# A change to a kernel

A Trainium2 kernel in raw Bass. Each change is traced through the code before it is run; then its result is given, and at the end why.

## The inputs

From the reference program:

~~~python
kernel_name = 'mk_seq_postln_d2_jaxref_r4_341c7e'
~~~

The reference program's inputs, by name, type and shape:

~~~text
L0_attn_x: float32 [4, 512, 512]
L0_attn_qk_w: float32 [512, 512]
L0_attn_vg_w: float32 [1024, 512]
L0_attn_o_w: float32 [512, 512]
L0_attn_a_w: float32 [16, 512]
L0_attn_b_w: float32 [16, 512]
L0_attn_b_bias: float32 [16]
L0_attn_beta_bias: float32 [16]
L0_attn_A_log: float32 [16]
L0_attn_dt_bias: float32 [16]
L0_attn_q_conv_w: float32 [256, 1, 4]
L0_attn_k_conv_w: float32 [256, 1, 4]
L0_attn_v_conv_w: float32 [512, 1, 4]
L0_ffn_gate_weight: float32 [8, 512]
L0_ffn_gate_up_weights: float32 [8, 704, 512]
L0_ffn_down_weights: float32 [8, 512, 352]
L0_ffn_shared_gate_up: float32 [1408, 512]
L0_ffn_shared_down: float32 [512, 704]
L1_attn_in_proj_w: float32 [2048, 512]
L1_attn_conv_w: float32 [1024, 4]
L1_attn_conv_b: float32 [1024]
L1_attn_x_proj_w: float32 [160, 1024]
L1_attn_dt_proj_w: float32 [1024, 128]
L1_attn_dt_proj_b: float32 [1024]
L1_attn_A_log: float32 [1024, 16]
L1_attn_D: float32 [1024]
L1_attn_out_proj_w: float32 [512, 1024]
L1_ffn_W_up: float32 [2048, 512]
L1_ffn_W_gate: float32 [2048, 512]
L1_ffn_W_down: float32 [512, 2048]
~~~

## The kernel

This version passes the check below. Parts that the changes do not touch are left out, as marked.

~~~python
from contextlib import ExitStack
import numpy as np
import concourse.bass as bass
from concourse import mybir
F32 = mybir.dt.float32
F32R = mybir.dt.float32r
BF16 = mybir.dt.bfloat16
U32 = mybir.dt.uint32
ALU = mybir.AluOpType
ACT = mybir.ActivationFunctionType
AX_X = mybir.AxisListType.X
ds = bass.ds
P = 128
B, T, D = 4, 512, 512
KT = D // P
NTOK = B * T
H, DK, DV = 16, 16, 32
# ... lines 18 to 22 left out
NQKV = 8
# ... lines 24 to 26 left out
GUW = 2 * D + P
# ... lines 28 to 34 left out
WALL = WGU + 3 * D
DI, NS, DTR = 1024, 16, 128
NDT = DI // P
# ... lines 38 to 41 left out
EPS_RMS = float(np.finfo(np.float32).eps)
# ... lines 43 to 46 left out
    def link(self, ins):
        self.n += 1
        ins.then_inc(self.sem, 1)
        self.eng.wait_ge(self.sem, self.base + self.n)
def build(nc, a, out):
    ctx = ExitStack()
    with ctx:
        def sb(name, shape, dt=F32):
            return ctx.enter_context(nc.sbuf_tensor(name, shape, dt))
# ... lines 56 to 68 left out
        guh = [rview(at, 2 * D) for at in (37888, 38912, 33024, 34048)]
        gul = [rview(at, 2 * D) for at in (39936, 40960, 35072, 36096)]
        dnh = [rview(at, D) for at in (41984, 42496, 37120, 37632)]
        dnl = [rview(at, D) for at in (43008, 43520, 38144, 42496)]
# ... lines 73 to 88 left out
        ar = sb("arena", [P, 47104])
# ... lines 90 to 104 left out
        vtok = view(28672 + 6144, 2048, "p (t c) -> p t c", t=KT)
        EX = 36864
        acc = view(EX, 1024, "p (s t) -> p s t", s=2)
        qks = view(EX + 1024, 2048, "p (c t) -> p c t", c=4)
        sq = view(EX + 3072, 2048, "p (c t) -> p c t", c=4)
        gst = view(EX + 5120, 2048, "p (c t) -> p c t", c=4)
        vst = view(EX + 7168, 2048, "p (c t) -> p c t", c=4)
        rows = view(EX + 9216, 1024, "p (s t) -> p s t", s=2)
        PM = view(EX + 6144, 4096, "p (j l i) -> p j l i", j=CH, l=2 * TL)
        PT = view(12288, 4096, "p (j l i) -> p j l i", j=CH, l=2 * TL)
        ptmp = view(16384, 3600)
        KQX = view(EX, 4096, "p (s l w m) -> p s l w m", s=2, l=TL, w=2)
        KX, QX = KQX[:, :, :, 0], KQX[:, :, :, 1]
        TX = view(EX + 4096, 2048, "p (s l m) -> p s l m", s=2, l=TL)
        AX_ = view(EX + 6144, 2048, "p (s l m) -> p s l m", s=2, l=TL)
        KDX = view(EX + 8192, 2048, "p (s l m) -> p s l m", s=2, l=TL)
        tmpA = sb("tmpA", [P, 4, 512])
        dec = sb("dec", [P, 4, TL * NCH])
        bcol, nbg, gC, dcol = (dec[:, i].rearrange("p (l c) -> p l c", l=TL) for i in range(4))
        tA = tmpA[:].rearrange("p a t -> p (a t)")
        S = tA[:, 0:512].rearrange("p (s l v) -> p s l v", s=2, l=TL)
        R = tA[:, 512:1024].rearrange("p (s l v) -> p s l v", s=2, l=TL)
        Vn = tA[:, 1024:1536].rearrange("p (s l v) -> p s l v", s=2, l=TL)
        kst = tA[:, 1536:1792].rearrange("p (g m) -> p g m", g=HG)
        small = sb("small", [P, 64])
        cst = sb("cst", [P, a["cst"].shape[1]])
        c0 = [0]
        def const(n):
            c0[0] += n
            return cst[:, c0[0] - n:c0[0]]
        ident = const(P)
        selk = const(2 * 32).rearrange("p (c h) -> p c h", c=2)
        selkT = const(2 * P).rearrange("p (c m) -> p c m", c=2)
        bones = const(P)
        delta = const(T)
        smask = const(T)
        bmask = const(8)
        dl16 = const(CH * CH).rearrange("p (j i) -> p j i", j=CH)
# ... lines 143 to 149 stand in the diff
        malog = const(NDT * NS).rearrange("p (c n) -> p c n", c=NDT)
        epsc = sb("epsc", [P, 4])
        onesd = sb("onesd", [P, P])
        r_ix = sb("r_ix", [P, 4, 8], U32)
        dtb2 = sb("dtb2", [P, NDT])
# ... lines 155 to 161 stand in the diff
        w_exp = scratch("w_exp", (E, P, WGU))
        x_scr = scratch("x_scr", (NBLK * BLK, D))
        o_scr = scratch("o_scr", (NBLK * BLK, D))
        o_fm = scratch("o_fm", (B, H * DV, T))
        m_scr = scratch("m_scr", (P, TL * T))
        t_scr = scratch("t_scr", (P, TL * T))
        names = """consts xload wload conv_mm first_ok conv_ok qs_ok g_mm g_free g_out vt_out ab_mm gt_mm gt_a gt_d
        gt_row sq_ok nrm_mm std_ok rinv_ok bc_mm bc_used ab_used dch ach pch ini kx_ok g1_mm g_ev m_out
        m_in t_out t_in v_in pt_ok kx2_ok qx_ok tx_ok ax_ok kt_mm kdx_ok ks_mm r_ok tr_mm vn_ok st_mm
        s_ok o_mm o_ok osq_ok ostd_ok og_ok ms_mm kst_ok kst_mm xl_in on2 orv y_mm x_ok zr_out rl_out mk_ok sc_out gt_in0 gt_in1 ln_mean ln_c
        ln_c2 ln_sq ln_var ln_std ln_done out_done dvx lg_mm rt_d rt_a f_du f_g f_u
        f_s f_act xw_in cw_used c_mm c_first c_ok c_sil xp_mm xd_ok bc_out dt_mm dt_ok
        sp_a sp_d sp_f du_ok out_mm res_ok da_ok db_ok sc hc_ok red_mm ys_ok y_ok z_mm z_ok f_gh f_gs
        f_dh f_ds f_hh f_hl xh_ok xl_ok tw_in th_ok tl_ok ab_ok sum_mm sc_ok tq_ok t_g t_u t_s
        t_up t_act t_dn ach2 dch2 dch3""".split()
        names += [f"f_gin{i}" for i in range(4)] + [f"f_din{i}" for i in range(4)] + ["cw_in0", "cw_in1"] + [f"bc_in{q}" for q in range(2)]
        names += [f"o_out{b}" for b in range(B)] + ["ol_in0", "ol_in1"]
        s = {n: sem(n) for n in names}
        base = {}
        def renew(new, old, at):
            s[new], base[new] = s[old], at
        def wait(eng, name, n):
            eng.wait_ge(s[name], base[name] + n)
        for new, old, at in (
                ("xt_mm", "conv_mm", NQKV * B), ("xt_ok", "first_ok", NQKV * B), ("rk_mm", "gt_mm", B), ("sl_ok", "gt_row", B),
                ("rk_ini", "sq_ok", B), ("sh_mm", "nrm_mm", B), ("sx_ok", "std_ok", B), ("wh_ok", "rinv_ok", B),
                ("wl_ok", "bc_mm", 4 * B), ("bx_mm", "g_mm", 8 * B), ("bxh_ok", "ab_mm", 2 * B), ("bxl_ok", "gt_a", 2 * B),
                ("bg_mm", "gt_d", 2 * B), ("bu_mm", "qs_ok", NQKV * B), ("bs_ok", "kx_ok", NCH), ("ba_ok", "kx2_ok", NCH),
                ("bt_mm", "qx_ok", NCH), ("bah_ok", "tx_ok", NCH), ("bal_ok", "ax_ok", NCH), ("bd_mm", "ks_mm", NCH),
                ("bo_ok", "r_ok", 2 + NCH), ("cm_a", "tr_mm", NCH), ("cm_ok", "vn_ok", NCH), ("pad_ok", "st_mm", NCH), ("ct_mm", "kst_ok", NCH),
                ("cx_ok", "kst_mm", NCH),
                ("w_in0", "m_in", 256), ("w_in1", "t_out", 128), ("xr_in0", "xload", 64),
                ("xr_in1", "wload", 48), ("oo_out0", "g_out", 64), ("oo_out1", "vt_out", 64)):
            renew(new, old, at)
        lnsq = tmpA[:]
        lnstd = dec[:, 0:2].rearrange("p a t -> p (a t)")
        lnrs = dec[:, 2:4].rearrange("p a t -> p (a t)")
        ot = view(37888, 4096, "p (s k t) -> p s k t", s=2, k=KT)
# ... lines 200 to 203 left out
        gu = [view(at, 2 * D) for at in (25856, 26880, 27904, 28928, 29952, 30976)]
        dn = [view(at, D) for at in (29952, 30464, 30976, 31488, 32000, 32512)]
# ... lines 206 to 233 left out
        eid_i = sb("eid_i", [P, NBLK], U32)
# ... lines 235 to 246 left out
        spe = tmpA[:].rearrange("p c t -> p (c t)")
# ... lines 248 to 279 left out
        def root_act(act, q):
            act.wait_ge(s["ln_var"], q + 1)
            nc.scalar.activation(lnstd, psum[:, 7], ACT.Sqrt, bias=epsc[:, 1:2]).then_inc(s["ln_std"], 1)
# ... lines 283 to 285 left out
        def center_dve(dve, q):
            v = nc.vector
            xb = x[:, :, (q % B) * T:(q % B + 1) * T]
            dve.wait_ge(s["ln_mean"], q + 1)
            v.tensor_tensor(xb, xb, psum[:, 7].unsqueeze(1).broadcast_to([P, KT, T]), ALU.subtract).then_inc(s["ln_c"], 1)
# ... lines 291 to 296 left out
        def apply_scale_dve(dve, q):
            xb = x[:, :, (q % B) * T:(q % B + 1) * T]
            dve.wait_ge(s["ln_c2"], q + 1)
            nc.vector.tensor_tensor(xb, xb, lnrs.unsqueeze(1).broadcast_to([P, KT, T]), ALU.mult).then_inc(s["ln_done"], 1)
# ... lines 301 to 303 left out
        def mean_pe(pe, q):
            mm = nc.tensor.matmul
            pe.wait_ge(s["x_ok"], q + 1)
            xb = x[:, :, (q % B) * T:(q % B + 1) * T]
            for k in range(KT):
                ins = mm(psum[:, 7], onesd[:], xb[:, k], start=(k == 0), stop=(k == KT - 1))
# ... lines 310 to 317 left out
        def prepare_sync(sp, part):
            if part < 3:
                for k in range(8 * part, min(8 * part + 8, NBLK)):
                    sp.dma_start(x_scr[BLK * k:BLK * k + BLK].rearrange("(p r) c -> p r c", p=P),
                                 LT[:, 3].unsqueeze(1).broadcast_to([P, 2, D])).then_inc(s["zr_out"], 16)
            for e in range(2 * part, 2 * part + 2):
                f = FE * e
                while f < FE * (e + 1):
                    n = min(P - f % P, FE * (e + 1) - f)
                    to = w_exp[e].rearrange("p (q f) -> p q f", f=FE)[:, :, f - FE * e:f - FE * e + n]
                    at = a["gu0"][f // P][:, 0:2 * D].rearrange("p (q m) -> p q m", m=P)[:, :, f % P:f % P + n]
# ... lines 329 to 332 left out
        def moe_sync(sp):
            def shared(n):
# ... lines 335 to 337 left out
                elif n >= back:
                    sp.wait_ge(s["f_gs"], n - back + 1)
                sp.dma_start(gu[slot(n)], a["gu0"][EC + i][:, 0:2 * D]).then_inc(s[f"f_gin{u}"], 16)
# ... lines 341 to 343 left out
            def weights(k):
# ... lines 345 to 349 left out
                sp.dma_start(wraw[u][:, WGU:WGU + 2 * D].rearrange("p (j d) -> p j d", j=2),
                             dn_exp[ds(e, 1), 0:2 * P].rearrange("o (j p) d -> p (o j) d", p=P)).then_inc(s[f"w_in{u}"], 16)
                sp.dma_start(wraw[u][0:FT, WGU + 2 * D:WALL],
# ... lines 353 to 385 left out
        UN = 4 * NS
# ... lines 387 to 399 left out
        def scan_sync(sp):
# ... lines 401 to 412 left out
            def fill_bc(k):
                if k >= RING:
                    sp.wait_ge(s["hc_ok"], k - RING + 1)
                rows = bc_scr[k // UN].rearrange("(w n) t -> n w t", w=2)[unit(k % UN)[1]]
                sp.dma_start(BC[:, k % RING], rows.partition_broadcast(P)).then_inc(bc_in[k % RING][0], 16)
# ... lines 418 to 455 left out
        def moe_pool(pool):
# ... lines 457 to 459 left out
            for t in range(NT):
                wait(pool, "xt_ok", t + 1)
                for i in range(2):
                    at = bass.IndirectOffsetOnAxis(ap=slot_i[:, i * NT + t:i * NT + t + 1], axis=0)
# ... lines 464 to 466 left out
            def fetch(b):
                for t in range(4):
                    for i in range(2):
                        c = i * NT + 4 * b + t
                        at = bass.IndirectOffsetOnAxis(ap=slot_i[:, c:c + 1], axis=0)
# ... lines 472 to 510 left out
        def route_exp(act, b):
            act.wait_ge(s["rt_d"], b + 1)
            nc.scalar.activation(r_e, r_e, ACT.Exp).then_inc(s["rt_a"], 1)
        def moe_act(act):
            cp = nc.scalar.copy
            def silu(n):
# ... lines 517 to 519 left out
                nc.scalar.activation(hs[pair(n)], psum[:, 4], ACT.Silu).then_inc(s["f_s"], 1)
# ... lines 521 to 549 left out
            def silu_b(h):
# ... lines 551 to 553 left out
                nc.scalar.activation(hsil[:, h % 2], psum[:, G_BANK[h % 2], 0:FE], ACT.Silu).then_inc(s["bs_ok"], 1)
# ... lines 555 to 565 left out
            def scale_rows(i):
# ... lines 567 to 570 left out
                for w, o in ((0, ytk[:, t]), (1, G[b][:, t, 1])):
                    nc.scalar.activation(o, G[b][:, t, w], ACT.Identity, scale=wtop[:, w, i:i + 1]).then_inc(s["cm_a"], 1)
# ... lines 573 to 616 left out
        def scan_act(act):
            act.sem_inc(s["dt_ok"], 2)
            ch = Chain(act, s["ach2"])
            ch.link(nc.scalar.activation(negA2[:], malog.rearrange("p c n -> p (c n)"), ACT.Exp))
            ch.link(nc.scalar.mul(negA2[:], negA2[:], -1.0))
            ch.link(nc.scalar.mul(dtb2[:], mamc[:, :, 5], 2.0))
            def first_tap(b, c):
# ... lines 624 to 628 left out
                nc.scalar.activation(cacc[:, c % 2], psum[:, 4 + c % 2], ACT.Identity, scale=mamc[:, c, 3:4],
                                     bias=mamc[:, c, 4:5]).then_inc(s["c_first"], 1)
            def silu(b, c):
# ... lines 632 to 634 left out
                nc.scalar.activation(xs[:, b % 2, c], cacc[:, c % 2], ACT.Silu).then_inc(s["c_sil"], 1)
# ... lines 636 to 643 left out
            def dt_in(b, c0):
                for c in (c0, c0 + 1):
# ... lines 646 to 648 left out
                    nc.scalar.activation(dt[:, b % 2, c], psum[:, 4 + c % 2], ACT.Identity, bias=dtb2[:, c:c + 1]).then_inc(s["dt_ok"], 1)
            def exp_half(b, h):
# ... lines 651 to 653 left out
                ch.link(nc.scalar.activation(spe, dt[:, b % 2, 4 * h:4 * h + 4].rearrange("p c t -> p (c t)"), ACT.Abs))
                nc.scalar.activation(spe, spe, ACT.Exp, scale=-1.0).then_inc(s["sp_a"], 1)
            def log_half(b, h):
                act.wait_ge(s["sp_d"], 2 * b + h + 1)
                nc.scalar.activation(spu, spu, ACT.Ln).then_inc(s["sp_a"], 1)
            def decays(b, i):
# ... lines 660 to 662 left out
                for t in range(2):
# ... lines 664 to 666 left out
                    nc.scalar.activation(psum[:, 2 + t], dt[:, b % 2, j + t], ACT.Exp, scale=negA2[:, at:at + 1]).then_inc(s["da_ok"], 1)
# ... lines 668 to 733 left out
        def ternary_act(act):
# ... lines 735 to 737 left out
            for w in range(3):
                for h in range(4):
                    m = tgu[h][:, :, w] if w < 2 else tdn[h // 2][:, 4 * (h % 2):4 * (h % 2) + 4]
                    nc.scalar.activation(tg, m, ACT.Abs, accum_out=tsc[:, 4 * w + h:4 * w + h + 1]).then_inc(s["ab_ok"], 1)
# ... lines 742 to 744 left out
            def evac(n, u):
                act.wait_ge(s["t_act"], n + 1)
                act.wait_ge(s["t_g"], n + 1)
                nc.scalar.activation(ts[:, u % 2], psum[:, 4], ACT.Silu, scale=tsc[:, 15:16]).then_inc(s["t_s"], 1)
                act.wait_ge(s["t_u"], n + 1)
                nc.scalar.activation(tu[:, u % 2], psum[:, 5], ACT.Identity, scale=tsc[:, 16:17]).then_inc(s["t_up"], 1)
# ... lines 751 to 787 left out
        def slots_dve(dve, ch):
# ... lines 789 to 796 left out
            ch.link(v.tensor_scalar(tot_e, of_tile, float(D), None, ALU.mult))
# ... lines 798 to 820 left out
        def residual_only(dve, q):
            xb = x[:, :, (q % B) * T:(q % B + 1) * T]
            dve.wait_ge(s["y_mm"], q + 1)
            nc.vector.tensor_tensor(xb, xb, psum[:, 0:4], ALU.add).then_inc(s["x_ok"], 1)
        def moe_dve(dve, ch):
# ... lines 826 to 856 left out
            def add_shared(b):
                xb = x[:, :, b * T:(b + 1) * T]
# ... lines 859 to 861 left out
                v.tensor_tensor(xb, xb, psum[:, 0:4], ALU.add).then_inc(s["sx_ok" if b < B - 1 else "x_ok"], 1)
# ... lines 863 to 948 left out
        def residual_dve(dve, q):
            xb = x[:, :, (q % B) * T:(q % B + 1) * T]
            dve.wait_ge(s["y_mm"], q + 1)
            nc.vector.tensor_tensor(xb, xb, psum[:, 0:4], ALU.add).then_inc(s["x_ok"], 1)
            dve.wait_ge(s["x_ok"], q + 1)
            ln_dve(dve, q)
        def scan_dve(dve):
# ... lines 956 to 959 left out
            def conv(b, c):
                dve.wait_ge(s["c_first"], NDT * b + c + 1)
                o, ps = cacc[:, c % 2], psum[:, 4 + c % 2]
                for j in (1, 2, 3):
                    ins = v.scalar_tensor_tensor(out=o[:, j:], in0=ps[:, 0:T - j], scalar=mamc[:, c, 3 - j:4 - j],
# ... lines 965 to 996 left out
            def gate(b, c):
                xc, yc = xs[:, b % 2, c], dt[:, b % 2, c]
                dve.wait_ge(s["ys_ok"], NDT * b + c + 1)
                v.scalar_tensor_tensor(out=yc, in0=xc, scalar=mamd[:, c:c + 1], in1=yc, op0=ALU.mult,
# ... lines 1001 to 1004 left out
            def residual_tile(b, m):
                xb = x[:, m, b * T:(b + 1) * T]
# ... lines 1007 to 1010 left out
                v.tensor_tensor(xb, xb, psum[:, OUT_BANK[m]], ALU.add).then_inc(s["res_ok" if m < 3 else "x_ok"], 1)
# ... lines 1012 to 1060 left out
        def ternary_dve(dve):
# ... lines 1062 to 1066 left out
            ch.link(v.tensor_scalar(mean, mean, D / (F1 * D), EPS_T, ALU.mult, ALU.add))
# ... lines 1068 to 1092 left out
            def residual(b):
                q = 3 * B + b
                xb = x[:, :, b * T:(b + 1) * T]
                dve.wait_ge(s["y_mm"], q + 1)
                v.scalar_tensor_tensor(out=xb, in0=psum[:, 0:4], scalar=tsc[:, 17:18], in1=xb, op0=ALU.mult,
# ... lines 1098 to 1138 left out
        piece = ((P, 0, WGU // 2), (P, WGU // 2, WGU), (P, WGU, WGU + 2 * D), (FT, WGU + 2 * D, WALL))
        def moe_pe(pe):
# ... lines 1141 to 1177 left out
            def tile_in(t):
# ... lines 1179 to 1185 left out
                for k in range(KT):
                    ins = tr(psum[:, 7, k * P:(k + 1) * P], x[:, k, t * P:(t + 1) * P], ident)
# ... lines 1188 to 1195 left out
            def tokens_t(h):
# ... lines 1197 to 1203 left out
                for k in range(KT):
                    ins = tr(psum[:, 6, k * P:(k + 1) * P], xr[:, u, r, k * P:(k + 1) * P], ident)
                ins.then_inc(s["bx_mm"], 1)
            def gate_or_up_b(h, w):
# ... lines 1208 to 1214 left out
                elif h == 1:
# ... lines 1216 to 1226 left out
            def act_t(h):
# ... lines 1228 to 1233 left out
                for j in range(3):
                    ins = tr(psum[:, 7, j * P:(j + 1) * P], hact[:, h % 2, j * P:(j + 1) * P], ident)
                ins.then_inc(s["bt_mm"], 1)
            def down_b(h):
# ... lines 1238 to 1244 left out
                for j in range(3):
                    p, c, m = (P, P, FT)[j], WGU + D * j, slice(j * P, (j + 1) * P)
                    o, wh, wl = psum[:, 2 + h % 2], whi[u][0:p, c:c + D], wlo[u][0:p, c:c + D]
# ... lines 1248 to 1251 left out
            def combine_t(i):
# ... lines 1253 to 1258 left out
                for k in range(KT):
                    ins = tr(psum[:, 6, k * P:(k + 1) * P], ytk[:, t, k * P:(k + 1) * P], ident)
# ... lines 1261 to 1302 left out
        def scan_pe(pe):
            mm = nc.tensor.matmul
            pe.wait_ge(s["xw_in"], 32)
            def proj(kind, b, c, bank, done):
                n = slot_of(kind, b) + c // 2
                pe.wait_ge(s[f"cw_in{n % 2}"], 16 * (n // 2 + 1))
                for k in range(KT):
                    at = ((c % 2) * KT + k) * P
                    ins = mm(psum[:, bank], cw[:, n % 2, at:at + P], x[:, k, b * T:(b + 1) * T], start=(k == 0), stop=(k == KT - 1))
                ins.then_inc(s[done], 1)
                if c % 2:
                    pe.wait_ge(s[done], NDT * b + c + 1)
                    pe.sem_inc(s["cw_used"], 1)
            def x_tile(b, c):
# ... lines 1317 to 1325 left out
                proj("x", b, c, 4 + c % 2, "c_mm")
# ... lines 1327 to 1352 left out
            def sums(b, i):
# ... lines 1354 to 1357 left out
                for t in range(2):
                    ins = mm(psum[:, t], ident, dB[:, k % 4, t], start=(n == 0), stop=(n == NS - 1))
                ins.then_inc(s["red_mm"], 1)
            def z_tile(b, c):
# ... lines 1362 to 1365 left out
                proj("z", b, c, 4 + c % 2, "z_mm")
# ... lines 1367 to 1474 left out
        def _(sp):
# ... lines 1476 to 1481 left out
            for b in range(B):
                prepare_sync(sp, b)
                sp.wait_ge(s["g_free"], 2 + 8 * b + 4)
                sp.dma_start(g_scr[b], gst.rearrange("p c t -> p (c t)")).then_inc(s["g_out"], 16)
                sp.wait_ge(s["g_free"], 2 + 8 * b + 8)
                sp.dma_start(v_tok[b].rearrange("(t p) c -> p t c", p=P), vtok).then_inc(s["vt_out"], 16)
            sp.wait_ge(s["vt_out"], 16 * B)
            for hg in range(HG):
                for h in range(8):
                    c = (hg * 8 + h) * DV
                    sp.dma_start(V16[16 * h:16 * h + 16, hg],
# ... lines 1493 to 1517 left out
        def _(pool):
# ... lines 1519 to 1522 left out
            nc.gpsimd.memset(onesd[:], 1.0 / D).then_inc(s["ini"], 1)
            nc.gpsimd.memset(LT[:, 3], 0.0).then_inc(s["ini"], 1)
            pool.wait_ge(s["consts"], 16)
            pool.wait_ge(s["bc_used"], 4 + 4 * B)
            pool.wait_ge(s["qs_ok"], NQKV * B)
            pool.wait_ge(s["g_out"], 16 * B)
            pool.wait_ge(s["vt_out"], 16 * B)
            def expand(dst, src, i, done):
                nc.gpsimd.tensor_tensor(dst.rearrange("p l (h j) -> p l h j", h=8),
                                        src[:, :, ds(i * CH, CH)].unsqueeze(2).broadcast_to([P, TL, 8, CH]),
                                        bmask.unsqueeze(1).unsqueeze(3).broadcast_to([P, TL, 8, CH]),
                                        ALU.mult).then_inc(done, 1)
            with pool.Fori(0, NCH // 2) as half:
                for u in range(2):
                    c = 2 * half
                    pool.wait_ge(s["g1_mm"], c + u + 1)
                    expand(KX[:, u], KQ[:, 0], c + u, s["kx_ok"])
            pool.wait_ge(s["g1_mm"], 2 + NCH)
            with pool.Fori(0, NCH // 2) as half:
                for u in range(2):
                    c = 2 * half
                    pool.wait_ge(s["kt_mm"], c + u + 1)
                    pool.wait_ge(s["r_ok"], c + u + 2)
                    expand(KX[:, u], KQ[:, 0], c + u, s["kx2_ok"])
                    pool.wait_ge(s["o_mm"], c + u + 1)
                    expand(QX[:, u], QT, c + u, s["qx_ok"])
            for b in range(B):
                u = b % 2
                pool.wait_ge(s[f"ol_in{u}"], 32 * (b // 2 + 1))
                if b == 1:
                    route_consts_pool(pool)
                nc.gpsimd.tensor_tensor(gl[:, u], gl[:, u], ot[:, u], ALU.mult).then_inc(s["og_ok"], 1)
            moe_pool(pool)
            scan_pool(pool)
            ternary_pool(pool)
        @block.scalar
        def _(act):
            ch = Chain(act, s["ach"])
            act.wait_ge(s["ini"], 4)
            act.sem_inc(s["o_ok"], 2)
            act.wait_ge(s["consts"], 16)
# ... lines 1564 to 1571 stand in the diff
                    if c < NQKV:
# ... lines 1573 to 1592 stand in the diff
                        act.wait_ge(s["conv_ok"], 2 + NQKV * b + c)
                        dst = qks[:, c - 1] if c <= 4 else vst[:, c - 5]
                        nc.scalar.activation(dst, acc[:, (c - 1) % 2], ACT.Silu).then_inc(s["qs_ok"], 1)
# ... lines 1596 to 1618 stand in the diff
                    act.wait_ge(s["ks_mm"], c + u + 1)
                    nc.scalar.copy(kst, psum[:, u, 0:HG * P].rearrange("p (g m) -> p g m", g=HG)).then_inc(s["kst_ok"], 1)
                    act.wait_ge(s["tr_mm"], c + u + 1)
                    nc.scalar.copy(Vn[:, u], psum[:, 6, 256:512].rearrange("p (l v) -> p l v", l=TL)).then_inc(s["vn_ok"], 1)
            def o_square(b):
                act.wait_ge(s[f"ol_in{b % 2}"], 32 * (b // 2 + 1))
                if b:
                    act.wait_ge(s["ms_mm"], 4 * b)
                nc.scalar.activation(osq, ot[:, b % 2], ACT.Square).then_inc(s["osq_ok"], 1)
            def o_root(b):
                if b:
                    act.wait_ge(s["on2"], 4 * b)
                for j in range(4):
                    act.wait_ge(s["ms_mm"], 4 * b + j + 1)
                    nc.scalar.activation(ostd[:, j], psum[:, 4 + j % 2], ACT.Sqrt, bias=epsc[:, 2:3]).then_inc(s["ostd_ok"], 1)
            o_square(0)
            o_root(0)
            for b in range(B):
                if b + 1 < B:
                    o_square(b + 1)
                    o_root(b + 1)
                if b:
                    route_exp(act, b - 1)
                square_act(act, b)
                root_act(act, b)
            route_exp(act, B - 1)
            moe_act(act)
            scan_act(act)
            ternary_act(act)
        @block.vector
        def _(dve):
            ch = Chain(dve, s["dch"])
            v = nc.vector
            gt = [gst[0:H, i] for i in range(4)]
            dve.wait_ge(s["consts"], 16)
            dve.sem_inc(s["conv_ok"], 2)
            dve.sem_inc(s["tl_ok"], 2)
            dve.sem_inc(s["bc_used"], 4)
            dve.sem_inc(s["ab_used"], 2)
            dve.sem_inc(s["g_ev"], 2)
            dve.sem_inc(s["kdx_ok"], 1)
            dve.sem_inc(s["r_ok"], 2)
            for b in range(B):
# ... lines 1662 to 1686 stand in the diff
                    dve.wait_ge(s["bc_mm"], 4 * b + i + 1)
                    dst = KQ[:, 1 - i // 2, (i % 2) * B + b]
                    v.scalar_tensor_tensor(out=dst, in0=qks[:, i], scalar=SCALE if i < 2 else 1.0,
                                           in1=psum[:, (i + 1) % 2], op0=ALU.mult, op1=ALU.mult).then_inc(s["bc_used"], 1)
                dve.wait_ge(s["bc_used"], 4 + 4 * (b + 1))
                if b == 3:
                    dve.wait_ge(s["zr_out"], 16 * NBLK)
                for hg in range(HG):
                    l = hg * B + b
                    dve.wait_ge(s["ab_mm"], 2 * b + hg + 1)
                    pa, pb = psum[:, 2], psum[:, 3]
                    a0, a1, gm, t3 = (tmpA[:, i] for i in range(4))
                    ch.link(v.tensor_tensor(a0, pa, smask, ALU.mult))
                    ch.link(v.tensor_tensor(a1, pa, a0, ALU.subtract))
                    ch.link(v.tensor_tensor_scan(LT[:, l], a0, delta, 0.0, ALU.mult, ALU.add))
                    ch.link(v.tensor_tensor_scan(gm, a0, a1, 0.0, ALU.mult, ALU.add))
                    ch.link(v.tensor_tensor(QT[:, l], KQ[:, 1, l], gm, ALU.mult))
                    ch.link(v.tensor_tensor(t3, gm, delta, ALU.mult))
                    c3 = "p (c i) -> p c i"
                    ch.link(v.tensor_reduce(nbg[:, l], t3.rearrange(c3, i=CH), AX_X, ALU.add))
                    ch.link(v.tensor_tensor(t3, pb, delta, ALU.mult))
                    ch.link(v.tensor_reduce(bcol[:, l], t3.rearrange(c3, i=CH), AX_X, ALU.add))
                    ch.link(v.scalar_tensor_tensor(out=nbg[:, l], in0=nbg[:, l], scalar=-1.0, in1=bcol[:, l],
                                                   op0=ALU.mult, op1=ALU.mult))
                    ch.link(v.tensor_tensor(LTB[:, l], LT[:, l], delta, ALU.subtract))
                    ch.link(v.tensor_copy(gC[:, l], gm.rearrange(c3, i=CH)[:, :, CH - 1]))
                    ch.link(v.tensor_copy(dcol[:, l], LT[:, l].rearrange(c3, i=CH)[:, :, CH - 1]))
                    v.tensor_tensor(LTB[:, l], LTB[:, l], pb, ALU.mult).then_inc(s["ab_used"], 1)
            dve.wait_ge(s["ab_used"], 2 + 2 * B)
            with dve.Fori(0, NCH // 2) as half:
                for u in range(2):
                    c = 2 * half
                    dve.wait_ge(s["g1_mm"], 2 + c + u + 1)
                    g = psum[:, u, 0:256].rearrange("p (l i) -> p l i", l=TL)
                    v.tensor_tensor(MT[:, :, ds((c + u) * CH, CH)], g[:, :, 0:CH], LTB[:, :, ds((c + u) * CH, CH)], ALU.mult)
                    v.tensor_tensor(AT[:, :, ds((c + u) * CH, CH)], g[:, :, CH:2 * CH], LT[:, :, ds((c + u) * CH, CH)],
                                    ALU.mult).then_inc(s["g_ev"], 1)
            dve.wait_ge(s["v_in"], 256)
            ch.link(v.tensor_tensor(V, V, bcol.unsqueeze(3).broadcast_to([P, TL, NCH, DV]), ALU.mult))
            dve.wait_ge(s["g_out"], 16 * B)
# ... lines 1727 to 1771 left out
                    dve.wait_ge(s["orv"], 4 * b + j + 1)
                    v.tensor_tensor(ot[:, b % 2, j], ostd[:, j], gl[:, b % 2, j], ALU.mult).then_inc(s["on2"], 1)
            gated(0)
            for b in range(B):
                if b + 1 < B:
                    gated(b + 1)
                if b == 0:
                    dve.wait_ge(s["xl_in"], 32)
                residual_only(dve, b)
                if b:
                    route_dve(dve, b - 1, ch)
                center_dve(dve, b)
                scale_dve(dve, b)
            route_dve(dve, B - 1, ch)
            moe_dve(dve, ch)
            scan_dve(dve)
            ternary_dve(dve)
        @block.tensor
        def _(pe):
            mm = nc.tensor.matmul
            pe.wait_ge(s["consts"], 16)
            pe.wait_ge(s["wload"], 48)
            pe.sem_inc(s["g1_mm"], 2)
            pe.sem_inc(s["o_mm"], 2)
            pe.sem_inc(s["kt_mm"], 2)
            pe.sem_inc(s["cw_used"], 2)
            pe.sem_inc(s["red_mm"], 4)
            pe.sem_inc(s["t_dn"], 4)
            for b in range(B):
                pe.wait_ge(s["xload"], 64)
                xb = xin[:, :, b * T:(b + 1) * T]
                def proj(c, bank, done):
                    for k in range(KT):
                        ins = mm(psum[:, bank], wproj[:, c, k], xb[:, k], start=(k == 0), stop=(k == KT - 1))
                    ins.then_inc(done, 1)
                def spread(hg):
                    if hg == 0:
                        pe.wait_ge(s["gt_row"], b + 1)
# ... lines 1810 to 1849 stand in the diff
                    mm(psum[:, bank], pace_l, pace_r, start=True, stop=True)
            pe.wait_ge(s["ab_used"], 2 + 2 * B)
            pace(2, 16)
            with pe.Fori(0, NCH // 2) as half:
                for u in range(2):
                    c = 2 * half
                    pe.wait_ge(s["kx_ok"], c + u + 1)
                    pe.wait_ge(s["g_ev"], c + u + 1)
                    for l in range(TL):
                        if l in (2, 4, 6):
                            pace(2, 1)
                        ins = mm(psum[:, u, l * 32:(l + 1) * 32], KX[:, u, l], KQ[:, :, l, ds((c + u) * CH, CH)], start=True, stop=True)
                    ins.then_inc(s["g1_mm"], 1)
            with pe.Fori(0, NCH // 2) as half:
                for u in range(2):
                    c = 2 * half
                    i = c + u
                    pe.wait_ge(s["kx2_ok"], i + 1)
                    pe.wait_ge(s["s_ok"], i + 1)
                    for l in range(TL):
                        q = DV * (l % B)
                        ins = mm(psum[q:q + DV, u, l // B * P:(l // B + 1) * P], S[:, u, l], KX[:, u, l], start=True, stop=True)
                    ins.then_inc(s["ks_mm"], 1)
                    def keys_t(ls):
                        for l in ls:
                            ins = nc.tensor.transpose(psum[:, 4 + l // 4, (l % 4) * P:(l % 4 + 1) * P], KX[:, u, l], ident)
                        return ins
                    pe.wait_ge(s["kdx_ok"], i + 1)
                    keys_t(range(4))
                    pe.wait_ge(s["kst_ok"], i + 1)
                    for g in range(HG):
                        ins = nc.tensor.transpose(psum[:, 6, g * P:(g + 1) * P], kst[:, g], ident)
                    ins.then_inc(s["kst_mm"], 1)
                    keys_t(range(4, TL)).then_inc(s["kt_mm"], 1)
                    pace(u, 1)
                    pe.wait_ge(s["r_ok"], 2 + i + 1)
                    pe.wait_ge(s["tx_ok"], i + 1)
                    for l in range(TL):
# ... lines 1888 to 1924 left out
                if b:
                    logits_pe(pe, b - 1)
                mean_pe(pe, b)
                pace(0, 11)
                var_pe(pe, b)
            logits_pe(pe, B - 1)
            moe_pe(pe)
            scan_pe(pe)
            ternary_pe(pe)
def kernel(**inp):
    import concourse.bacc as bacc
    from concourse.bass_utils import run_bass_kernel_spmd as run
    g = {k: np.asarray(v) for k, v in inp.items()}
    f = np.float32
    def tiles(w):
        r, c = w.shape
        return np.ascontiguousarray(w.reshape(r // P, P, c // P, P).transpose(3, 0, 2, 1))
    def lhs(w):
        return np.ascontiguousarray(w.T.reshape(w.shape[1] // P, P, w.shape[0]).transpose(1, 0, 2))
    def flat(v):
        return v.reshape(P, -1)
    p = np.arange(P)
    tok = np.arange(T)
    selk = np.zeros((P, 2, 32), f)
    selkT = np.zeros((P, 2, P), f)
    for c in range(2):
        for h in range(8):
            selk[16 * h:16 * h + 16, c, 8 * c + h] = 1
            for r in (0, 32):
                selkT[r + 8 * c + h, c, 16 * h:16 * h + 16] = 1
    delta = (p[:, None] % CH == tok[None] % CH).astype(f)
    bones = (p[:, None] // DV == p[None] // DV).astype(f) * f(1 / DV)
    smask = np.broadcast_to((tok % CH != 0).astype(f), (P, T))
    bmask = (p[:, None] // CH == np.arange(8)[None]).astype(f)
    dl16 = np.broadcast_to(np.eye(CH, dtype=f).reshape(1, -1), (P, CH * CH))
    iota8 = np.broadcast_to(np.arange(E, dtype=f), (P, E))
    conv = np.concatenate([g["L0_attn_q_conv_w"], g["L0_attn_k_conv_w"], g["L0_attn_v_conv_w"]])[:, 0]
    convw = conv.reshape(NQKV, P, 4).transpose(1, 0, 2)
# ... lines 1963 to 1975 stand in the diff
        "wproj": tiles(np.concatenate([g["L0_attn_qk_w"], g["L0_attn_vg_w"]])),
        "wo": lhs(g["L0_attn_o_w"]),
    }
    gu_w = g["L0_ffn_gate_up_weights"]
    sh = g["L0_ffn_shared_gate_up"]
    fs = sh.shape[0] // 2
    rows_all = NC0 * P
    gate = np.zeros((rows_all, D), f)
    up = np.zeros((rows_all, D), f)
    down = np.zeros((rows_all, D), f)
    gate[:E * FE] = gu_w[:, :FE].reshape(E * FE, D)
    up[:E * FE] = gu_w[:, FE:].reshape(E * FE, D)
    down[:E * FE] = g["L0_ffn_down_weights"].transpose(0, 2, 1).reshape(E * FE, D)
    gate[E * FE:E * FE + fs] = sh[:fs]
    up[E * FE:E * FE + fs] = sh[fs:]
    down[E * FE:E * FE + fs] = g["L0_ffn_shared_down"].T
    def gate_up(gt, upw, n):
        t = np.stack([gt.reshape(n, P, KT, P), upw.reshape(n, P, KT, P)])
        return t.transpose(1, 4, 3, 0, 2)
    gu0 = np.zeros((NC0, P, GUW), f)
    gu0[:, :, :2 * D] = gate_up(gate, up, NC0).reshape(NC0, P, 2 * D)
    own = np.minimum(np.arange(rows_all) // FE, E).reshape(NC0, P)
    for e in range(E + 1):
        gu0[:, e, 2 * D:] = own == e
    wu, wg, wd = g["L1_ffn_W_up"], g["L1_ffn_W_gate"], g["L1_ffn_W_down"]
    gu1 = np.stack([wu.reshape(NC1, P, KT, P), wg.reshape(NC1, P, KT, P)]).transpose(4, 1, 0, 3, 2).reshape(P, -1)
    dn1 = np.ascontiguousarray(wd.T).reshape(NC1, P, D).transpose(1, 0, 2).reshape(P, -1)
    arrays.update({
        "gu0": gu0,
        "dn0": down.reshape(NC0, P, D),
        "inw": tiles(g["L1_attn_in_proj_w"]).reshape(P, 8, 1024),
        "outw": lhs(g["L1_attn_out_proj_w"]).reshape(P, NDT, KT, P).transpose(0, 2, 1, 3).reshape(P, KT, 1024),
        "xpw": lhs(g["L1_attn_x_proj_w"]),
        "dtw": lhs(g["L1_attn_dt_proj_w"]).reshape(P, DI),
        "gu1": gu1,
        "dn1": dn1,
    })
    nc = bacc.Bacc("TRN2", target_bir_lowering=False, num_devices=1)
    arrays = {n: np.ascontiguousarray(v) for n, v in arrays.items()}
# ... lines 2015 to 2020 left out
    return np.ascontiguousarray(y.transpose(2, 1, 0)).reshape(B, T, D)
~~~

## The check

Each version is built for the chip and then run in the instruction-level simulator with its race detector on. The run must end, and the outputs must be finite and agree with the reference within bounds. A version can fail by a data race, a semaphore race, a deadlock, NaN or inf, wrong values, a read of memory that it has not written, or a refusal by the build. The simulator fills memory that was never written with NaN and refuses most reads of bytes that still belong to an earlier tile.

## Change 1, to the kernel above

~~~diff
--- before.py
+++ after.py
@@ -143,7 +143,7 @@
         iota8 = const(8)
         convw = const(NQKV * 4).rearrange("p (c j) -> p c j", c=NQKV)
         hp = const(4)
-        wab = const(KT * 32).rearrange("p (k m) -> p k m", k=KT)
+        wab = const(KT * 48).rearrange("p (k m) -> p k m", k=KT)
         gw = const(KT * E).rearrange("p (k e) -> p k e", k=KT)
         mamc = const(NDT * 6).rearrange("p (c j) -> p c j", c=NDT)
         mamd = const(NDT)
@@ -155,7 +155,7 @@
         negA2 = sb("negA2", [P, NDT * NS])
         tsc = sb("tsc", [P, 24])
         negA = sb("negA", [H, 1])
-        bb = sb("bb", [H, 1])
+        bb = sb("bb", [48, 1])
         psum = ctx.enter_context(nc.psum_tensor("psum", [P, 8, 512], F32))
         g_scr = scratch("g_scr", (B, P, 4 * T))
         v_tok = scratch("v_tok", (B, T, H * DV))
@@ -1564,8 +1564,7 @@
             act.sem_inc(s["g_free"], 2)
             ch.link(nc.scalar.activation(small[0:H, 0:1], hp[0:H, 3:4], ACT.Exp))
             ch.link(nc.scalar.mul(negA[:], small[0:H, 0:1], -1.0))
-            ch.link(nc.scalar.activation(bb[:], hp[0:H, 1:2], ACT.Identity, bias=hp[0:H, 2:3]))
-            rw = rows[0:H]
+            ch.link(nc.scalar.activation(bb[32:48], hp[32:48, 1:2], ACT.Identity, bias=hp[32:48, 2:3]))
             gt = [gst[0:H, i] for i in range(4)]
             for b in range(B):
                 for c in range(NQKV + 1):
@@ -1573,20 +1572,8 @@
                         act.wait_ge(s["conv_mm"], NQKV * b + c + 1)
                         if c >= 2 or b:
                             act.wait_ge(s["qs_ok"], NQKV * b + c - 1)
-                        nc.scalar.activation(acc[:, c % 2], psum[:, 6 + c % 2], ACT.Identity,
+                        nc.scalar.activation(acc[:, c % 2], psum[:, 4 + c % 4], ACT.Identity,
                                              scale=convw[:, c, 3:4]).then_inc(s["first_ok"], 1)
-                    if c == 2:
-                        act.wait_ge(s["gt_mm"], b + 1)
-                        if b:
-                            act.wait_ge(s["g_out"], 16 * b)
-                            act.wait_ge(s["ab_mm"], 2 * b)
-                        ch.link(nc.scalar.activation(rw[:, 1], psum[0:H, 3], ACT.Sigmoid, bias=bb[:]))
-                        ch.link(nc.scalar.activation(gt[0], psum[0:H, 2], ACT.Identity, bias=hp[0:H, 0:1]))
-                        ch.link(nc.scalar.activation(gt[1], gt[0], ACT.Abs))
-                        nc.scalar.activation(gt[1], gt[1], ACT.Exp, scale=-1.0).then_inc(s["gt_a"], 1)
-                    if c == 3:
-                        act.wait_ge(s["gt_d"], 2 * b + 1)
-                        nc.scalar.activation(gt[3], gt[2], ACT.Ln).then_inc(s["gt_a"], 1)
                     if c:
                         if c == 1 and b:
                             act.wait_ge(s["bc_used"], 4 + 4 * b)
@@ -1596,23 +1583,34 @@
                     if c == 4:
                         act.wait_ge(s["qs_ok"], NQKV * b + 4)
                         nc.scalar.activation(sq, qks, ACT.Square).then_inc(s["sq_ok"], 1)
+                        act.wait_ge(s["gt_mm"], b + 1)
+                        if b:
+                            act.wait_ge(s["g_out"], 16 * b)
+                            act.wait_ge(s["ab_mm"], 2 * b)
+                        ch.link(nc.scalar.activation(rows[32:48, 1], psum[32:48, 2], ACT.Sigmoid, bias=bb[32:48]))
+                        ch.link(nc.scalar.activation(gt[0], psum[0:H, 2], ACT.Identity, bias=hp[0:H, 0:1]))
+                        ch.link(nc.scalar.activation(gt[1], gt[0], ACT.Abs))
+                        nc.scalar.activation(gt[1], gt[1], ACT.Exp, scale=-1.0).then_inc(s["gt_a"], 1)
                     if c == 5:
-                        act.wait_ge(s["gt_d"], 2 * b + 2)
-                        nc.scalar.activation(rw[:, 0], gt[0], ACT.Exp, scale=negA[:]).then_inc(s["gt_row"], 1)
+                        act.wait_ge(s["gt_d"], 2 * b + 1)
+                        nc.scalar.activation(gt[3], gt[2], ACT.Ln).then_inc(s["gt_a"], 1)
                     if c == 6:
                         act.wait_ge(s["nrm_mm"], b + 1)
                         if b:
                             act.wait_ge(s["ab_used"], 2 + 2 * b)
                         nc.scalar.activation(tmpA[0:64, 3], psum[0:64, 0], ACT.Sqrt, bias=epsc[0:64, 0:1]).then_inc(s["std_ok"], 1)
+                    if c == 7:
+                        act.wait_ge(s["gt_d"], 2 * b + 2)
+                        nc.scalar.activation(rows[0:H, 0], gt[0], ACT.Exp, scale=negA[:]).then_inc(s["gt_row"], 1)
                 for i in range(4):
                     act.wait_ge(s["g_mm"], 8 * b + i + 1)
-                    nc.scalar.activation(gst[:, i], psum[:, 4 + i % 2], ACT.Silu).then_inc(s["g_free"], 1)
+                    nc.scalar.activation(gst[:, i], psum[:, 4 + i], ACT.Silu).then_inc(s["g_free"], 1)
                 if b:
                     act.wait_ge(s["vt_out"], 16 * b)
                 for i in range(4):
                     act.wait_ge(s["g_mm"], 8 * b + 4 + i + 1)
                     nc.scalar.copy(vtok[:, :, i * P:(i + 1) * P],
-                                   psum[:, 4 + i % 2].rearrange("p (t c) -> p t c", t=4)).then_inc(s["g_free"], 1)
+                                   psum[:, 4 + i].rearrange("p (t c) -> p t c", t=4)).then_inc(s["g_free"], 1)
             with act.Fori(0, NCH // 2) as half:
                 for u in range(2):
                     c = 2 * half
@@ -1662,25 +1660,25 @@
                 for c in range(NQKV):
                     dve.wait_ge(s["first_ok"], NQKV * b + c + 1)
                     o = acc[:, c % 2]
-                    ps = psum[:, 6 + c % 2]
+                    ps = psum[:, 4 + c % 4]
                     for j in (1, 2, 3):
                         ins = v.scalar_tensor_tensor(out=o[:, j:], in0=ps[:, 0:T - j], scalar=convw[:, c, 3 - j:4 - j],
                                                      in1=o[:, j:], op0=ALU.mult, op1=ALU.add)
                         if j < 3:
                             ch.link(ins)
                     ins.then_inc(s["conv_ok"], 1)
-                    if c == 1:
+                    if c == 5:
                         dve.wait_ge(s["gt_a"], 2 * b + 1)
                         v.tensor_scalar(gt[2], gt[1], 1.0, None, ALU.add).then_inc(s["gt_d"], 1)
                         dve.wait_ge(s["gt_d"], 2 * b + 1)
                         ch.link(v.scalar_tensor_tensor(out=gt[1], in0=gt[2], scalar=-1.0, in1=gt[1], op0=ALU.add, op1=ALU.subtract))
-                    if c == 2:
+                        ch.link(v.tensor_scalar(rows[32:48, 1], rows[32:48, 1], 2.0, None, ALU.mult))
+                    if c == 6:
                         dve.wait_ge(s["gt_a"], 2 * b + 2)
                         ch.link(v.tensor_tensor(gt[3], gt[3], gt[1], ALU.subtract))
                         v.scalar_tensor_tensor(out=gt[0], in0=gt[0], scalar=0.0, in1=gt[3], op0=ALU.max,
                                                op1=ALU.add).then_inc(s["gt_d"], 1)
-                        ch.link(v.tensor_scalar(rows[0:H, 1], rows[0:H, 1], 2.0, None, ALU.mult))
-                    if c == 5:
+                    if c == 7:
                         dve.wait_ge(s["std_ok"], b + 1)
                         v.reciprocal(tmpA[0:64, 2], tmpA[0:64, 3]).then_inc(s["rinv_ok"], 1)
                 for i in range(4):
@@ -1810,40 +1808,55 @@
                     else:
                         pe.wait_ge(s["ab_used"], 2 + 2 * b + 1)
                     mm(psum[:, 2], selkT[0:H, hg], rows[0:H, 0], start=True, stop=True)
-                    mm(psum[:, 3], selkT[0:H, hg], rows[0:H, 1], start=True, stop=True).then_inc(s["ab_mm"], 1)
+                    mm(psum[:, 3], selkT[32:48, hg], rows[32:48, 1], start=True, stop=True).then_inc(s["ab_mm"], 1)
+                def ring_wait(j):
+                    if j >= 12:
+                        pe.wait_ge(s["g_free"], 2 + 8 * b + j - 12 + 1)
+                    elif j >= 4:
+                        pe.wait_ge(s["conv_ok"], 2 + NQKV * b + j - 4 + 1)
+                    elif b:
+                        pe.wait_ge(s["g_free"], 2 + 8 * b - 4 + j + 1)
+                def gate_tile(i):
+                    ring_wait(NQKV + i)
+                    proj(NQKV + i, 4 + i, s["g_mm"])
+                def values_t(i):
+                    ring_wait(NQKV + 4 + i)
+                    pe.wait_ge(s["qs_ok"], NQKV * b + 4 + i + 1)
+                    for t in range(KT):
+                        ins = nc.tensor.transpose(psum[:, 4 + i, t * P:(t + 1) * P], vst[:, i, t * P:(t + 1) * P], ident)
+                    ins.then_inc(s["g_mm"], 1)
+                def inverse_norms(i):
+                    if i >= 2:
+                        pe.wait_ge(s["bc_used"], 4 + 4 * b + i - 1)
+                    r = 32 * (i // 2)
+                    mm(psum[:, (i + 1) % 2], selkT[r:r + 32, i % 2], tmpA[r:r + 32, 2], start=True, stop=True).then_inc(s["bc_mm"], 1)
                 for c in range(NQKV):
-                    pe.wait_ge(s["conv_ok"], NQKV * b + c + 1)
-                    proj(c, 6 + c % 2, s["conv_mm"])
-                    if c == 1:
+                    ring_wait(c)
+                    proj(c, 4 + c % 4, s["conv_mm"])
+                    if c == 3:
                         pe.wait_ge(s["ab_used"], 2 + 2 * b)
-                        for w in range(2):
-                            for k in range(KT):
-                                ins = mm(psum[0:H, 2 + w], wab[:, k, w * H:(w + 1) * H], xb[:, k], start=(k == 0), stop=(k == KT - 1))
+                        for k in range(KT):
+                            ins = mm(psum[0:48, 2], wab[:, k], xb[:, k], start=(k == 0), stop=(k == KT - 1))
                         ins.then_inc(s["gt_mm"], 1)
-                    if c == 5:
+                    if c == 6:
                         pe.wait_ge(s["sq_ok"], b + 1)
                         pe.wait_ge(s["bc_used"], 4 + 4 * b)
                         for i in range(4):
                             ins = mm(psum[32 * (i // 2):32 * (i // 2) + 32, 0], selk[:, i % 2], sq[:, i], start=(i % 2 == 0), stop=(i % 2 == 1))
                         ins.then_inc(s["nrm_mm"], 1)
+                gate_tile(0)
+                gate_tile(1)
                 pe.wait_ge(s["rinv_ok"], b + 1)
+                inverse_norms(0)
+                inverse_norms(1)
+                gate_tile(2)
+                inverse_norms(2)
+                inverse_norms(3)
+                spread(0)
+                gate_tile(3)
                 for i in range(4):
-                    if i >= 2:
-                        pe.wait_ge(s["bc_used"], 4 + 4 * b + i - 1)
-                    r = 32 * (i // 2)
-                    mm(psum[:, (i + 1) % 2], selkT[r:r + 32, i % 2], tmpA[r:r + 32, 2], start=True, stop=True).then_inc(s["bc_mm"], 1)
-                spread(0)
-                for i in range(4):
-                    pe.wait_ge(s["g_free"], 8 * b + i + 1)
-                    proj(NQKV + i, 4 + i % 2, s["g_mm"])
-                    if i == 2:
-                        spread(1)
-                for i in range(4):
-                    pe.wait_ge(s["g_free"], 8 * b + 4 + i + 1)
-                    pe.wait_ge(s["qs_ok"], NQKV * b + 4 + i + 1)
-                    for t in range(KT):
-                        ins = nc.tensor.transpose(psum[:, 4 + i % 2, t * P:(t + 1) * P], vst[:, i, t * P:(t + 1) * P], ident)
-                    ins.then_inc(s["g_mm"], 1)
+                    values_t(i)
+                spread(1)
             pace_l, pace_r = ident.bitcast(BF16)[:, 0:P], delta.bitcast(BF16)[:, 0:T]
             def pace(bank, n):
                 for _ in range(n):
@@ -1963,13 +1976,14 @@
     hp = np.zeros((P, 4), f)
     for i, n in enumerate(("L0_attn_dt_bias", "L0_attn_b_bias", "L0_attn_beta_bias", "L0_attn_A_log")):
         hp[:H, i] = g[n]
+        hp[32:32 + H, i] = g[n]
     mamc = np.concatenate([g["L1_attn_conv_w"], g["L1_attn_conv_b"][:, None], g["L1_attn_dt_proj_b"][:, None]],
                           axis=1).reshape(NDT, P, 6).transpose(1, 0, 2)
     mamd = g["L1_attn_D"].reshape(NDT, P).T
     malog = g["L1_attn_A_log"].reshape(NDT, P, NS).transpose(1, 0, 2)
     cst = np.concatenate([flat(np.ascontiguousarray(v)) for v in (
         np.eye(P, dtype=f), selk, selkT, bones, delta, smask, bmask, dl16, iota8, convw, hp,
-        lhs(np.concatenate([g["L0_attn_a_w"], g["L0_attn_b_w"]])), lhs(g["L0_ffn_gate_weight"]), mamc, mamd, malog)], axis=1)
+        lhs(np.concatenate([g["L0_attn_a_w"], np.zeros((16, D), f), g["L0_attn_b_w"]])), lhs(g["L0_ffn_gate_weight"]), mamc, mamd, malog)], axis=1)
     arrays = {
         "cst": cst,
         "x": lhs(g["L0_attn_x"].reshape(NTOK, D)),
~~~

### Trace

1. Hunks in order.
   - `wab` widens from 4*32 to 4*48 columns of `cst`.
   - `bb` goes from [16,1] to [48,1].
   - ACT: `bb[32:48]`, with `rw` removed. The conv bank goes from `6 + c % 2` to `4 + c % 4`. The gate scalars move from c==2/3/5 to c==4/5/7. Sigmoid reads `psum[32:48, 2]` into `rows[32:48, 1]`. Gate and value evacuations use bank `4 + i`.
   - DVE: the same conv banks. The `gt` steps move from c==1/2 to c==5/6, and the reciprocal moves to c==7.
   - PE: `spread` takes beta from partitions 32:48. `ring_wait` is new, gt becomes one 48-column group in bank 2, and the norms, gates, values and spreads are reordered.
   - Host: `hp[32:48]` is filled, and 16 zero rows sit between the a and b weights.

2. Constants. Host row counts are 16 + 16 + 16 = 48, so `lhs` gives [P, 4, 48], matching `const(KT * 48)`; the later constants shift on both sides alike. Output rows 0:16 are a, 16:32 are zero and 32:48 are b. `hp[32:32 + H, i] = g[n]` fills all four columns, so `bb[32:48]` reads written values. `bb[0:32]` is never read.

3. Space. The printed allocations, in bytes per partition:
   - arena 188416, tmpA 8192, dec 4096 (TL 8, NCH 32), small 256.
   - cst 128+64+256+128+512+512+8+256+8+32+4+192+32+48+8+128 = 2316 words = 9264.
   - epsc 16, onesd 512, r_ix 128, dtb2 32, negA2 512, tsc 96, negA and bb 8, eid_i about 96.
   
   The sum is 211624, against about 208 KiB. Growth is 256 bytes and about 1,200 remain for allocations in left-out lines. The full total cannot be formed, so a small risk of refusal stays.

4. Operand legality. `selkT[32:48, hg]` and `rows[32:48, 1]` both start at partition 32, and the host fills selkT rows `r + 8 * c + h` for r=32, which covers 32..47. The two spread matmuls come from different row tiles. Do they share a bank? The first writes bank 2 and the second bank 3, so the row-tile collision in the Trainium skill's "PSUM — Partial Sum Buffer" does not arise. The gt group writes `psum[0:48, 2]`, one start at k=0. ACT inputs and outputs start at 32, a legal quadrant start.

5. The ring. Jobs j=0..7 are conv, 8..11 gates and 12..15 values, all in bank 4 + j%4.
   - b=0: j=0..3 need nothing. j=4 waits conv_ok >= 3, the first conv after the seed of 2. j=8 waits 7, conv 4 in bank 4. j=11 waits 10, conv 7.
   - j=12 waits g_free >= 3, gate 0 evacuated. j=15 waits 6.
   - b=1: j=0 waits g_free >= 2+8-4+0+1 = 7, value 0 of b=0. j=3 waits 10.
   - b=3: j=15 waits 2+24+4 = 30, gate 3.
   
   DVE waits `first_ok` before its conv, so conv_ok also covers ACT's read of that bank. The ring closes.

6. Does a loop of waits exist? For each b, PE runs conv 0..3, then gt after `ab_used >= 2+2b` (both uses of the previous b). Conv 4, 5 and 6 need only conv 0, 1 and 2. ACT c==4 finishes silu 3, then the square, then finds gt_mm. DVE c==5 needs first_ok +6 (ACT c==5, before its gt_d wait) and gt_a 2b+1 (ACT c==4). ACT c==5 then gets gt_d 2b+1 and runs Ln. PE c==6 gets sq_ok and issues the norm sums; ACT c==6 takes nrm_mm. DVE c==6 takes gt_a 2b+2 from ACT c==5. PE conv 7 needs conv 3. ACT c==7 takes gt_d 2b+2. DVE c==7 takes std_ok from ACT c==6. No cycle appears here.

7. PE tail: gates 0 and 1 need conv 4 and 5. Norms need `rinv_ok`. Gate 2 needs conv 6. Norms 2 and 3 need bc_used +1 and +2, which DVE gives after the conv loop. `spread(0)` needs gt_row from ACT c==7. Values need ACT's gate evacuations and qs_ok. `spread(1)` needs DVE's hg=0 work, which needs only spread(0). DVE at hg=1 waits for spread(1), and PE's values depend on nothing later in DVE. At b=3 DVE waits zr_out, which SP issues in parts 0..2. It terminates.

8. The doubled beta. Sigmoid is linked before gt_a, then DVE at c==5 multiplies under `ch.link`. DVE's gt_d 2b+2 follows, ACT waits it, and gt_row releases `spread(0)`. The factor 2 is therefore visible before PE reads. On the next b Sigmoid overwrites after `ab_mm >= 2b`, both reads done. `rows[0:H, 0]` at c==7 follows that same wait.

9. `gt` aliases `gst[0:H]`. Formerly gate 0's g_mm came after spread(0), hence after gt_row; now it does not. ACT's Exp at c==7 reads gt[0], then ACT's Silu overwrites `gst[:, 0]` with no wait implying the Exp is complete. Is that a race? It is a write after a read on one engine. The PSUM page gives ScalarE a strict FIFO queue, and the measured same-engine hazard in "VectorE: DVE Perf Modes" is read after write. The code's `ternary_act` loop already rewrites `tg` twelve times on ACT, with no wait on a printed line, so perhaps same-engine reuse is accepted, for writes at least. For a later write after an earlier read the Trainium skill does not say outright; this remains the residual race risk. gt[1], gt[2] and gt[3] are last read before gt_d 2b+2, which ACT waits.

10. Banks 0 to 3 and tmpA. Norm sums use bank 0 after bc_used 4+4b. ACT reads it before std_ok, and rinv_ok precedes the bank-0 broadcast. Bank 2's gt values are read by ACT before gt_row, then spread(0) overwrites. DVE's write to `tmpA[:, 2]` follows ab_mm, later on PE than the norm reads. ACT's `tmpA[0:64, 3]` keeps its ab_used wait.

11. After the loop, values now occupy banks 6 and 7, and `keys_t` and the kst transposes reuse 4, 5 and 6. PE there waits kx2_ok; Pool waited `vt_out >= 16 * B`, and SP issued it after g_free 34. All evacuations are covered. The last spread(1) now follows the values, so vt_out no longer implies that `rows` was read. Pool's first writes are KX in EX..EX+4096, while rows is EX+9216 on, and the later phase on PE begins after `ab_used >= 2 + 2 * B`. The V16 load starts on vt_out. Its view line is left out, but V is live while the EX region holds KQX to KDX, so overlap with rows is not indicated.

12. Renewed bases per run: conv_mm 32, gt_mm 4, gt_row 4, gt_a 8, gt_d 8, g_mm 32, bc_mm 16, ab_mm 8, qs_ok 32. Each equals the `at` value in the list.

13. Weighing: no certain fault was found. The remaining risks are the same-engine overwrite of `gst[:, 0]`, the unseen SBUF total, and left-out views. The riskiest new access is PE writing a ring bank still being read; `pe.wait_ge(s["conv_ok"], 2 + NQKV * b + j - 4 + 1)` and the two g_free waits close it. The forecast is a pass.

Verdict before the run: it passes the check (chance of passing: 85 in 100).

### Result

The version failed with a data race.

~~~text
RaceCondition: Single-core race (core 0)
WRITE(arena) without proper synchronization with prior op READ(arena) which is Activation instruction #26, but this WRITE is only synchronized with Activation instructions through #24.
Prior Instruction I-3048 : ACT Activation wait:S[gt_d]>=2 out=[dt.float32@arena_set+46080:[[47104, 16], [1, 512]]] in=[dt.float32@arena_set+41984:[[47104, 16], [1, 512]], 0, dt.float32@negA_set:[[1, 16], [1, 1]], 0] func=ActivationFunctionType.Exp  update:S[gt_row]++1
Current Instruction I-3052 : ACT Activation wait:S[g_mm]>=1 out=[dt.float32@arena_set+41984:[[47104, 128], [1, 512]]] in=[dt.float32@psum_set+2048:[[4096, 128], [1, 512]], 0, 1, 0] func=ActivationFunctionType.Silu  update:S[g_free]++1
~~~

## Trying a fix

Step 9 already found this fault: I-3048 is the `gt_row` Exp reading `gt[0]` at arena 41984, and I-3052 the Silu rewriting `gst[:, 0]`, synchronized only through Activation #24, not #26. The Silu needs ACT to wait for `gt_row` at `b + 1`.

~~~diff
--- before.py
+++ after.py
@@ -1603,4 +1603,5 @@
                         act.wait_ge(s["gt_d"], 2 * b + 2)
                         nc.scalar.activation(rows[0:H, 0], gt[0], ACT.Exp, scale=negA[:]).then_inc(s["gt_row"], 1)
+                act.wait_ge(s["gt_row"], b + 1)
                 for i in range(4):
                     act.wait_ge(s["g_mm"], 8 * b + i + 1)
~~~

`gt_row` rises once per b, on the Exp that reads `gt[0]`, so the wait for `b + 1` puts that read before every gate Silu. The Exp precedes the wait on ACT and needs only `gt_d`, so no deadlock arises, and no space is added. `gt[1]` to `gt[3]` are covered through `gt_d`. The risk left is a second fault hidden behind the first, perhaps in an overlay on a left-out line, since the run stopped early. A pass is likely. Chance of passing: 87 in 100.

The patched version passed the check.

The pass confirms that, with the wait on `gt_row` at `b + 1`, the check finds no further fault behind the first; the patched version was not run on a chip. The patch cures the missing order and keeps the change's new PE order. Making PE wait for `gt_row` before `gate_tile(0)` should also order the pair, because ACT waits for that gate's `g_mm`; that form was not run.

## Why change 1 failed

The deciding rule comes from the message: a write after an earlier read on the same engine, here ScalarE, needs a wait or an explicit drain that proves the read complete. In the passing kernel PE ran `spread(0)`, with its own wait on `gt_row`, before the first gate `proj`, so ACT's wait on `g_mm` carried that proof.

Harm on a chip is not run and not settled. The Trainium skill's pages call ScalarE's queue strict FIFO and say that back-to-back ACTIVATEs overlap by about 93 ns.

The trace in hindsight. Step 9 found the exact pair and the lost order, then let it go as a "residual race risk". It took "same-engine reuse is accepted" from `ternary_act`'s repeated writes of `tg`. Those are writes after writes with left-out lines around them, so they say nothing about a write after a read. It also leaned on strict FIFO, which does not show that an earlier read is complete.

The printed code held a closer precedent. Before ACT overwrites `acc[:, c % 2]`, which ACT's own Silu read, it runs `act.wait_ge(s["qs_ok"], NQKV * b + c - 1)`, a wait on its own semaphore for this same kind of reuse. No such wait stood between the Exp and the gate Silu.

Step 13 then ranked the pair below a pass and named the ring banks as the riskiest access, though step 9 had left its own question open.

To carry over. When work is moved ahead of an instruction whose wait also proved a read complete, recheck every write that the moved work releases against the earlier reads of the same bytes, aliases included. This checker wants the read's completion proved before the write, by a direct wait, through another engine's waits or by an explicit drain, even when both are on one engine, such as ScalarE here.
